# Moving the shared expert's last hidden-block high part from the scalar engine to the vector engine, with new semaphore bookkeeping

A Trainium2 kernel in raw Bass, reviewed for correctness before it was run.

## The reference

~~~python
import numpy as np
import jax
import jax.numpy as jnp
def _softmax(x, axis=-1):
    return jax.nn.softmax(x, axis=axis)
def _gelu(x):
    return jax.nn.gelu(x, approximate=True)
def _silu(x):
    return jax.nn.silu(x)
def _sigmoid(x):
    return jax.nn.sigmoid(x)
def _layernorm(x, axis=-1, eps=1e-05):
    m = jnp.mean(x, axis=axis, keepdims=True)
    v = jnp.var(x, axis=axis, keepdims=True)
    return (x - m) / jnp.sqrt(v + eps)
def _scatter_add(tgt, idx, src, axis=0):
    return tgt.at[idx].add(src)
def _segment_sum(src, seg, n):
    return jax.ops.segment_sum(src, seg, n)
kernel_name = 'mk_seq_preln_d1_jaxref_r4_123956'
def setup_inputs(seed: int=0):
    np.random.seed(seed)
    _w = jnp.asarray
    def _L0_attn_setup():
        import jax, jax.numpy as jnp
        import numpy as np
        B, S, D, H = (4, 1024, 256, 16)
        DH = D // H
        key = jax.random.key(seed)
        ks = jax.random.split(key, 6)
        std = 0.02
        return {'hidden_states': jax.random.normal(ks[0], (B, S, D), jnp.float32), 'Wq': jax.random.normal(ks[1], (D, D), jnp.float32) * std, 'bq': jnp.zeros((D,), jnp.float32), 'Wqa': jax.random.normal(ks[2], (D, H), jnp.float32) * std, 'bqa': jnp.zeros((H,), jnp.float32), 'Wk': jax.random.normal(ks[3], (D, D), jnp.float32) * std, 'bk': jnp.zeros((D,), jnp.float32), 'Wka': jax.random.normal(ks[4], (D, H), jnp.float32) * std, 'bka': jnp.zeros((H,), jnp.float32), 'Wt': jax.random.normal(ks[5], (D, D), jnp.float32) * std, 'bt': jnp.zeros((D,), jnp.float32)}
    _L0_attn_in = _L0_attn_setup()
    def _L0_ffn_setup():
        import jax, jax.numpy as jnp
        import numpy as np
        D, H, O, E, TOPK = (256, 1024, 256, 8, 2)
        B, S = (4, 256)
        key = jax.random.key(seed)
        ks = jax.random.split(key, 12)
        std = 0.02
        return {'hidden_states': jax.random.normal(ks[0], (B, S, D), dtype=jnp.float32), 'norm_weight': jnp.ones((D,), dtype=jnp.float32), 'router_w': jax.random.normal(ks[1], (E, D), dtype=jnp.float32) * std, 'sw1': jax.random.normal(ks[2], (D, H), dtype=jnp.float32) * (1.0 / np.sqrt(D)), 'sb1': jnp.zeros((H,), dtype=jnp.float32), 'sw2': jax.random.normal(ks[3], (H, O), dtype=jnp.float32) * (1.0 / np.sqrt(H)), 'sb2': jnp.zeros((O,), dtype=jnp.float32), 'ew1': jax.random.normal(ks[4], (E, D, H), dtype=jnp.float32) * (1.0 / np.sqrt(D)), 'eb1': jnp.zeros((E, H), dtype=jnp.float32), 'ew2': jax.random.normal(ks[5], (E, H, O), dtype=jnp.float32) * (1.0 / np.sqrt(H)), 'eb2': jnp.zeros((E, O), dtype=jnp.float32)}
    _L0_ffn_in = _L0_ffn_setup()
    _d = {'L0_attn_hidden_states': _L0_attn_in['hidden_states'], 'L0_attn_Wq': _L0_attn_in['Wq'], 'L0_attn_bq': _L0_attn_in['bq'], 'L0_attn_Wqa': _L0_attn_in['Wqa'], 'L0_attn_bqa': _L0_attn_in['bqa'], 'L0_attn_Wk': _L0_attn_in['Wk'], 'L0_attn_bk': _L0_attn_in['bk'], 'L0_attn_Wka': _L0_attn_in['Wka'], 'L0_attn_bka': _L0_attn_in['bka'], 'L0_attn_Wt': _L0_attn_in['Wt'], 'L0_attn_bt': _L0_attn_in['bt'], 'L0_ffn_norm_weight': _L0_ffn_in['norm_weight'], 'L0_ffn_router_w': _L0_ffn_in['router_w'], 'L0_ffn_sw1': _L0_ffn_in['sw1'], 'L0_ffn_sb1': _L0_ffn_in['sb1'], 'L0_ffn_sw2': _L0_ffn_in['sw2'], 'L0_ffn_sb2': _L0_ffn_in['sb2'], 'L0_ffn_ew1': _L0_ffn_in['ew1'], 'L0_ffn_eb1': _L0_ffn_in['eb1'], 'L0_ffn_ew2': _L0_ffn_in['ew2'], 'L0_ffn_eb2': _L0_ffn_in['eb2']}
    _x0 = _d['L0_attn_hidden_states']
    _d['L0_attn_hidden_states'] = jax.random.normal(jax.random.fold_in(jax.random.key(seed), 1), (2, 2048, 256), dtype=_x0.dtype)
    del _x0
    return _d
def reference(L0_attn_hidden_states, L0_attn_Wq, L0_attn_bq, L0_attn_Wqa, L0_attn_bqa, L0_attn_Wk, L0_attn_bk, L0_attn_Wka, L0_attn_bka, L0_attn_Wt, L0_attn_bt, L0_ffn_norm_weight, L0_ffn_router_w, L0_ffn_sw1, L0_ffn_sb1, L0_ffn_sw2, L0_ffn_sb2, L0_ffn_ew1, L0_ffn_eb1, L0_ffn_ew2, L0_ffn_eb2):
    def _L0_attn_ref(hidden_states, Wq, bq, Wqa, bqa, Wk, bk, Wka, bka, Wt, bt):
        import jax, jax.numpy as jnp
        import numpy as np
        B, S, D, H = (4, 1024, 256, 16)
        DH = D // H
        b, s, dm = hidden_states.shape
        h = bqa.shape[0]
        dh = dm // h
        scale = 1.0 / np.sqrt(dh)
        mixed_q = hidden_states @ Wq + bq
        mixed_k = hidden_states @ Wk + bk
        q_score = (mixed_q @ Wqa + bqa) * scale
        q_w = jax.nn.softmax(q_score, axis=1)
        pooled_q = jnp.einsum('bsh,bshd->bhd', q_w, mixed_q.reshape(b, s, h, dh))
        pooled_q = pooled_q.reshape(b, 1, dm)
        mixed_qk = mixed_k * pooled_q
        k_score = (mixed_qk @ Wka + bka) * scale
        k_w = jax.nn.softmax(k_score, axis=1)
        pooled_k = jnp.einsum('bsh,bshd->bhd', k_w, mixed_qk.reshape(b, s, h, dh))
        wv = pooled_k[:, None, :, :] * mixed_q.reshape(b, s, h, dh)
        wv = wv.reshape(b, s, dm)
        return wv @ Wt + bt + mixed_q
    def _L0_ffn_ref(hidden_states, norm_weight, router_w, sw1, sb1, sw2, sb2, ew1, eb1, ew2, eb2):
        import jax, jax.numpy as jnp
        import numpy as np
        D, H, O, E, TOPK = (256, 1024, 256, 8, 2)
        B, S = (4, 256)
        b, s, d = hidden_states.shape
        var = jnp.mean(jnp.square(hidden_states), axis=-1, keepdims=True)
        normed = hidden_states * jax.lax.rsqrt(var + 1e-08) * norm_weight
        shared = jnp.maximum(normed @ sw1 + sb1, 0.0) @ sw2 + sb2
        flat = normed.reshape(-1, d)
        T = flat.shape[0]
        probs = jax.nn.sigmoid(flat @ router_w.T)
        scores, idx = jax.lax.top_k(probs, TOPK)
        w = scores / (jnp.sum(scores, axis=-1, keepdims=True) + 1e-06)
        comb = jnp.zeros((T, E), dtype=flat.dtype)
        comb = comb.at[jnp.arange(T)[:, None], idx].add(w)
        h = jnp.maximum(jnp.einsum('td,edh->teh', flat, ew1) + eb1[None, :, :], 0.0)
        eo = jnp.einsum('teh,eho->teo', h, ew2) + eb2[None, :, :]
        routed = jnp.einsum('teo,te->to', eo, comb)
        return shared + routed.reshape(b, s, -1)
    x = L0_attn_hidden_states
    x = x + _L0_attn_ref(_layernorm(x, axis=-1), L0_attn_Wq, L0_attn_bq, L0_attn_Wqa, L0_attn_bqa, L0_attn_Wk, L0_attn_bk, L0_attn_Wka, L0_attn_bka, L0_attn_Wt, L0_attn_bt)
    x = x + _L0_ffn_ref(_layernorm(x, axis=-1), L0_ffn_norm_weight, L0_ffn_router_w, L0_ffn_sw1, L0_ffn_sb1, L0_ffn_sw2, L0_ffn_sb2, L0_ffn_ew1, L0_ffn_eb1, L0_ffn_ew2, L0_ffn_eb2)
    return x
_drawn_inputs = setup_inputs
def setup_inputs(seed=0):
    import zlib
    import numpy as np
    out = dict(_drawn_inputs(seed))
    spreads = {'L0_attn_bq': (0.0, 0.1),
     'L0_attn_bqa': (0.0, 2.0),
     'L0_attn_bk': (0.0, 0.624),
     'L0_attn_bka': (0.0, 2.0),
     'L0_attn_bt': (0.0, 0.1),
     'L0_ffn_norm_weight': (1.0, 0.2),
     'L0_ffn_sb1': (0.0, 0.1),
     'L0_ffn_sb2': (0.0, 0.1),
     'L0_ffn_eb1': (0.0, 0.1),
     'L0_ffn_eb2': (0.0, 0.1)}
    factors = {'L0_attn_Wqa': 47.661, 'L0_attn_Wk': 25.165, 'L0_attn_Wka': 33.281, 'L0_attn_Wt': 5.296}
    for name, (base, spread) in spreads.items():
        noise = np.random.default_rng([zlib.crc32(name.encode()), seed]).standard_normal(out[name].shape)
        drawn = base * np.exp(spread * noise) if base else spread * noise
        out[name] = jnp.asarray(drawn.astype(out[name].dtype))
    for name, factor in factors.items():
        out[name] = (out[name] * factor).astype(out[name].dtype)
    return out
~~~

## The kernel before

This version passed the check below.

Parts that the change does not touch are left out, as marked.

~~~python
from contextlib import ExitStack
import numpy as np
import concourse.bass as bass
from concourse import mybir
ALU = mybir.AluOpType
ACT = mybir.ActivationFunctionType
F32 = mybir.dt.float32
F32R = mybir.dt.float32r
I32 = mybir.dt.int32
U32 = mybir.dt.uint32
X = mybir.AxisListType.X
P = 128
D, KD = 256, 2
H, MH = 1024, 8
E = 8
NH = 16
B, S = 2, 2048
T = B * S
NT = T // P
CH = 4
NC = NT // CH
ROWS = {"S": 4, "A": 4, "B": 2, "C": 1}
PATTERN = "ABACABACABCABACABACABCABABC"
NA, NBT, NCT = (PATTERN.count(k) for k in "ABC")
SLOTS = NA + NBT + NCT
UNITS = 4 * NA + 2 * NBT + NCT
ROW_B, ROW_C, ROW_END = 4 * NA * P, (4 * NA + 2 * NBT) * P, UNITS * P
SH = NT // 4
SA = 5
SZ = SH - SA
FIND = 2
CW = 72
NP = 2 * NT
PAIRS = 8
MAXU = T // P
W2 = KD * H
EPS_LN, EPS_RMS, EPS_W = 1e-5, 1e-8, 1e-6
SCALE = float(D // NH) ** -0.5
C_ID, C_TRI, C_ONE = 0, P, 2 * P
C_EYE = 3 * P
C_HM = C_EYE + KD * D
C_IOTA = C_HM + KD * NH
C_SCAN = C_IOTA + NT * E
C_THR = C_SCAN + E * NT
C_RHO = C_THR + E * MAXU
C_CUM = C_RHO + SLOTS * E
C_LANE = C_CUM + 3 * E
C_TILE = C_LANE + P
C_ROW = C_TILE + NP
C_HILO = C_ROW + 1
C_ALL = C_HILO + 1
A_WQ, A_WK, A_WT = 0, KD * D, 2 * KD * D
A_WQT, A_WKT = 3 * KD * D, 4 * KD * D
A_WQA = 5 * KD * D
A_WKA = A_WQA + KD * 32
A_BQ = A_WKA + KD * 32
A_BK = A_BQ + KD
A_RW = A_BK + KD
A_BQA = A_RW + KD * 32
A_BKA = A_BQA + 1
A_ALL = A_BKA + 1
def build(nc, x, consts, attn, norm, bt, wpack, b1pack, b2pack, out):
    with ExitStack() as ctx:
        def sb(name, shape, dt=F32):
            return ctx.enter_context(nc.sbuf_tensor(name, shape, dt))
        def ps(name, shape):
            return ctx.enter_context(nc.psum_tensor(name, shape, F32))
        def sem(name):
            return ctx.enter_context(nc.semaphore(name))
        zs = nc.dram_tensor("token_in", [T, D], F32).ap()
        ys = nc.dram_tensor("token_out", [2 * T, D], F32).ap()
        x_sb = sb("x_sb", [P, NT, D])
        with ExitStack() as experts:
            w3 = experts.enter_context(nc.sbuf_tensor("w3", [P, 2, W2], F32R))
# ... lines 75 to 105 left out
        whi, wlo = ([pair[:, i, :] for pair in wpair] for i in range(2))
        b1 = sb("b1", [P, 2, MH])
        b2 = sb("b2", [P, 2, D])
        b2s = sb("b2s", [P, D])
        with ExitStack() as routing:
            lane_hot = routing.enter_context(nc.sbuf_tensor("lane_hot", [P, 2, PAIRS, P], F32R))
# ... lines 112 to 122 left out
        place = late[:, 0:2 * NP].rearrange("p (s n) -> p s n", s=2)
        part = late[:, 2 * NP:4 * NP].bitcast(U32).rearrange("p (s n) -> p s n", s=2)
        found = late[:, 4 * NP:4 * NP + 3 * CW].rearrange("p (s c) -> p s c", s=3)
        yo = flat[:, 0:4 * D].rearrange("p (r d) -> p r d", r=4)
        with ExitStack() as early:
            z_sb = early.enter_context(nc.sbuf_tensor("z_sb", [P, NT, D], F32))
            att = early.enter_context(nc.sbuf_tensor("att", [P, A_ALL], F32))
            cpair = early.enter_context(nc.sbuf_tensor("cpair", [2, B, D], F32R))
            one2 = early.enter_context(nc.sbuf_tensor("one2", [2, P], F32R))
            stats = early.enter_context(nc.sbuf_tensor("stats", [P, NT, 6], F32))
            ssum, sdif, sm2, mean, var, vare, rstd, nmr = (
                early.enter_context(nc.sbuf_tensor(name, [P, NT], F32))
                for name in ("ssum", "sdif", "sm2", "mean", "var", "vare", "rstd", "nmr"))
            gk = early.enter_context(nc.sbuf_tensor("gk", [P, KD, B, 32], F32))
            pool_sb = early.enter_context(nc.sbuf_tensor("pool_sb", [P, B, KD, NH], F32))
        xhl = sb("xhl", [P, KD, 2, 512], F32R)
        hid = sb("hid", [P, 4, 512])
        hhi = sb("hhi", [P, MH * 512], F32R)
        hlo = sb("hlo", [P, MH * 512], F32R)
        RING = 4
        ring = [xT[:, r].rearrange("p k n -> p (k n)").rearrange("p (k t d) -> p k t d", k=2, t=2) for r in range(RING)]
        spot = w[:, 2].rearrange("p s n -> p (s n)")
        HOT = PAIRS * CW
        value_hot = [spot[:, 2 * i * HOT:2 * (i + 1) * HOT].rearrange("p (n s c) -> p n s c", s=2, c=CW) for i in range(2)]
        unit_hot = [spot[:, (4 + i) * HOT:(5 + i) * HOT].rearrange("p (n c) -> p n c", c=CW) for i in range(2)]
        psT = ps("psT", [P, 2, 512])
        psU = ps("psU", [P, 4, 512])
        psD = ps("psD", [P, 2, 512])
        ident = cst[:, C_ID:C_ID + P]
# ... lines 152 to 179 left out
        C_POOL, C_HEAD = 0, D
        C_FOLD = C_HEAD + KD * NH
        C_MAX, C_SUM, C_SB = C_FOLD + KD * 32, C_FOLD + KD * 32 + 1, C_FOLD + KD * 32 + 2
        x_loaded = [sem(f"x_loaded{c}") for c in range(NC)]
        cst_loaded, att_loaded, bt_loaded = sem("cst_loaded"), sem("att_loaded"), sem("bt_loaded")
        raw_loaded = [sem("raw_loaded0"), sem("raw_loaded1")]
        b_loaded = [sem("b_loaded0"), sem("b_loaded1")]
        w_hi = [sem("w1_hi"), sem("w2_hi")]
        w_lo = [sem("w1_lo"), sem("w2_lo")]
        xhi_ready, xlo_ready = sem("xhi_ready"), sem("xlo_ready")
        hhi_ready, hlo_ready, rank_read = sem("hhi_ready"), sem("hlo_ready"), sem("rank_read")
        xin_loaded = [sem("xin_loaded0"), sem("xin_loaded1")]
        z_stored = [sem(f"z_stored{i}") for i in range(3)]
        unit_hot_ready, lane_hot_ready, value_hot_ready = sem("unit_hot_ready"), sem("lane_hot_ready"), sem("value_hot_ready")
        found_ps = sem("found_ps")
        y_stored = [sem(f"y_stored{r}") for r in range(4)]
        idx_ready = sem("idx_ready")
        bias_loaded = sem("bias_loaded")
        half_added, bias_added = sem("half_added"), sem("bias_added")
        dve_step, pool_step = sem("dve_step"), sem("pool_step")
        var_ready, rstd_ready = sem("var_ready"), sem("rstd_ready")
        nmr_ready, xn_even, xn_odd = sem("nmr_ready"), sem("xn_even"), sem("xn_odd")
        xnT_ps, xnT_ready = sem("xnT_ps"), sem("xnT_ready")
        fold_ps, fold_sb = sem("fold_ps"), sem("fold_sb")
        rowmax_ready, rowmaxT_ps, headmax_ready = sem("rowmax_ready"), sem("rowmaxT_ps"), sem("headmax_ready")
        max_ps = sem("max_ps")
        score_ps, bias_ready, prob_ready = sem("score_ps"), sem("bias_ready"), sem("prob_ready")
        pooled_div, pooledT_ps = sem("pooled_div"), sem("pooledT_ps")
        rsum_ready, probT_ps, probT_ready = sem("rsum_ready"), sem("probT_ps"), sem("probT_ready")
        pooled_ps, pooled_sb = sem("pooled_ps"), sem("pooled_sb")
        headed_ps, headed_sb = sem("headed_ps"), sem("headed_sb")
        mix_ready, m_ps, m_ready, crow_ready = sem("mix_ready"), sem("m_ps"), sem("m_ready"), sem("crow_ready")
        proj_ps, x1_ready = sem("proj_ps"), sem("x1_ready")
        var2_ready, zscale_ready = sem("var2_ready"), sem("zscale_ready")
        z_even, z_odd, zT_ps, zT_ready = sem("z_even"), sem("z_odd"), sem("zT_ps"), sem("zT_ready")
        nmr2_ready = sem("nmr2_ready")
        logits_sb, lgT_ps = sem("logits_sb"), sem("lgT_ps")
        logits_ps, el_ready, onehot_ready = sem("logits_ps"), sem("el_ready"), sem("onehot_ready")
        rank_ps, routed = sem("rank_ps"), sem("routed")
        up_ps, hid_ready, down_done, out_done = sem("up_ps"), sem("hid_ready"), sem("down_done"), sem("out_done")
        blkT_ps = sem("blkT_ps")
        combined_half = sem("combined_half")
        token_rows = [sem(f"token_rows{r}") for r in range(RING)]
        combined, out_stored = sem("combined"), sem("out_stored")
        kinds = "S" * SA + PATTERN + "S" * SZ
        NG = len(kinds)
        nrow = [ROWS[k] for k in kinds]
        G0 = [sum(2 * r for r in nrow[:g]) for g in range(NG + 1)]
        Q0 = [sum(nrow[:g]) for g in range(NG + 1)]
        use = [min(max(g - SA + 1, 0), SLOTS + 1) for g in range(NG)]
        nth = [kinds[:g].count(kinds[g]) for g in range(NG)]
        slot_of = [nth[g] + {"A": 0, "B": NA, "C": NA + NBT}[kinds[g]] for g in range(SA, SA + SLOTS)]
        unit_of = [{"A": 4 * nth[g], "B": 4 * NA + 2 * nth[g], "C": 4 * NA + 2 * NBT + nth[g]}[kinds[g]]
                   for g in range(SA, SA + SLOTS)]
        casts = [sum(2 * nrow[f] for f in range(g) if kinds[f] in "BC") for g in range(NG)]
        QX = Q0[SA + SLOTS] - Q0[SA]
        rows_of_side = [sum(nrow[SA + i] for i in range(j + 1) if i % 2 == j % 2) for j in range(SLOTS)]
        block = ctx.enter_context(nc.Block())
        @block.sync
        def _(sp):
            def load_x(c):
                sp.dma_start(x_sb[:, c * CH:(c + 1) * CH, :],
                             x_rows[:, c * CH:(c + 1) * CH, :]).then_inc(x_loaded[c], 16)
            load_x(0)
            load_x(1)
            sp.dma_start(cst[:, :], consts).then_inc(cst_loaded, 16)
            load_x(2)
            load_x(3)
            sp.dma_start(att[:, :], attn).then_inc(att_loaded, 16)
            sp.dma_start(nw[:, :], norm).then_inc(att_loaded, 16)
            for c in range(4, NC):
                load_x(c)
            sp.dma_start(bt_bc[:, :], bt.to_broadcast([P, D])).then_inc(bt_loaded, 16)
            def matrix(u, h, e):
                if u >= 1:
                    sp.wait_ge(w_lo[h], u)
                src = wpack[e] if isinstance(e, int) else wpack[bass.ds(e, 1)].rearrange("a p n -> (a p) n")
                sp.dma_start(raw[:, h, :], src[:, h * W2:(h + 1) * W2]).then_inc(raw_loaded[h], 16)
            def biases(u, e):
                if isinstance(e, int):
                    one, two = b1pack[e], b2pack[e:e + 1, :]
                else:
                    one, two = b1pack[bass.ds(e, 1)].rearrange("a p n -> (a p) n"), b2pack[bass.ds(e, 1), :]
                sp.dma_start(b1[:, u % 2, :], one).then_inc(b_loaded[u % 2], 16)
                sp.dma_start(b2[:, u % 2, :], two.to_broadcast([P, D])).then_inc(b_loaded[u % 2], 16)
            matrix(0, 0, E)
            matrix(0, 1, E)
            biases(0, E)
            sp.dma_start(b2s[:, :], b2pack[E:E + 1, :].to_broadcast([P, D])).then_inc(bias_loaded, 16)
            for c in range(NC):
                sp.wait_ge(z_even, 2 * (c + 1))
                sp.wait_ge(z_odd, 2 * (c + 1))
                sp.dma_start(zs_rows[:, c * CH:(c + 1) * CH, :],
                             z_sb[:, c * CH:(c + 1) * CH, :]).then_inc(z_stored[0 if c < 2 else 1 if c < 4 else 2], 16)
            def store_rows(n):
                t = 2 * n
                sp.wait_ge(combined, 2 * n + 2)
# ... lines 277 to 297 left out
            for r in range(4):
                sp.wait_ge(y_stored[r], 16 * len(range(r, QX, 4)))
            sp.wait_ge(w_lo[1], SLOTS + 2)
            for n in range(NT // 2):
# ... lines 302 to 311 left out
        def _(pool):
# ... lines 313 to 340 left out
            for j in range(3):
                for q in range(nrow[SA + j]):
                    gather(j, q)
            for j in range(SLOTS):
                if j + 3 < SLOTS:
                    for q in range(nrow[SA + j + 3]):
                        gather(j + 3, q)
                for q in range(nrow[SA + j]):
                    scatter(j, q)
        @block.tensor
        def _(pe):
# ... lines 352 to 384 left out
            def score(i):
# ... lines 386 to 391 left out
                for k in range(KD):
                    for g in range(4):
                        n = 4 * b + g
                        last = mm(psU[32 * g:32 * g + 32, b, :], aq[:, k, :] if r == 0 else bk_[:, b, k, :],
                                  xT[:, n, k, :], start=(k == 0), stop=(k == KD - 1))
                last.then_inc(score_ps, 1)
# ... lines 398 to 406 left out
            def turn_probs(i):
                b = i % B
                pe.wait_ge(prob_ready, i + 1)
                for j in range(4):
                    last = nc.tensor.transpose(psU[:, 2 + b, j * P:(j + 1) * P], prob[:, b, j * P:(j + 1) * P], ident)
                last.then_inc(probT_ps, 1)
            def pool_rows(i):
# ... lines 414 to 436 left out
            def mix(b):
                pe.wait_ge(mix_ready, b + 1)
                for k in range(KD):
                    for n in range(KD):
                        mm(psU[:, b, k * D:(k + 1) * D], wqT[:, n, k * P:(k + 1) * P], gt[:, b, n, :],
                           start=(n == 0), stop=(n == KD - 1))
                for n in range(KD):
# ... lines 444 to 446 left out
            def project(q):
# ... lines 448 to 454 left out
                for tt in range(2):
                    t = 2 * q + tt
                    dst = psU[:, proj_bank[q], tt * D:(tt + 1) * D]
                    for k in range(KD):
                        mm(dst, xT[:, t // 4, k, t % 4 * P:(t % 4 + 1) * P], mt[:, b, k, :], start=(k == 0), stop=False)
# ... lines 460 to 471 left out
            def router(b):
                pe.wait_ge(zT_ready, (b + 1) * NT // 4)
                for k in range(KD):
                    for g in range(4):
                        n = 4 * b + g
                        last = mm(psD[32 * g:32 * g + 32, b, :], rwT[:, k, :], xT[:, n, k, :],
                                  start=(k == 0), stop=(k == KD - 1))
                last.then_inc(logits_ps, 1)
            def project_chunk(c):
                project(2 * c)
                project(2 * c + 1)
            def turn_chunk(c):
                turn_z(2 * c)
                turn_z(2 * c + 1)
            def ranks():
                pe.wait_ge(onehot_ready, 1)
                ohf = oh[:].rearrange("p t e -> p (t e)")
                mm(psD[:, 1, 0:NT * E], tri, ohf, start=True, stop=True)
                mm(psD[:, 1, NT * E:2 * NT * E], ones, ohf, start=True, stop=True).then_inc(rank_ps, 1)
            def turn(j):
                pe.wait_ge(xin_loaded[j % 2], 16 * rows_of_side[j])
                if j == 0:
                    pe.wait_ge(idx_ready, 1)
                for q in range(nrow[SA + j]):
                    for k in range(KD):
                        last = nc.tensor.transpose(psT[:, k, q * P:(q + 1) * P], xin[:, j % 2, q, k * P:(k + 1) * P], ident)
                last.then_inc(blkT_ps, 1)
            def find(i):
                pe.wait_ge(lane_hot_ready, i + 1)
                pe.wait_ge(value_hot_ready, i + 1)
                for n in range(PAIRS):
                    last = mm(psT[:, 0, 0:2 * CW], lane_hot[:, i % 2, n, :],
                              value_hot[i % 2][:, n].rearrange("p s c -> p (s c)"),
                              start=(i == 0 and n == 0), stop=(i == NP // PAIRS - 1 and n == PAIRS - 1))
                last.then_inc(found_ps, 1)
            def up(g, slot, groups=None):
                pe.wait_ge(xhi_ready, g + 1)
                rows, per = nrow[g] * P, 4 // nrow[g]
                for j in groups or range(2 * nrow[g]):
                    n = G0[g] + j
                    if n >= 4:
                        pe.wait_ge(hid_ready, n - 3)
                    for i in range(per):
                        acc = psU[:, n % 4, i * rows:(i + 1) * rows]
                        cols = [slice(k * H + (j * per + i) * P, k * H + (j * per + i + 1) * P) for k in range(KD)]
                        for k in range(KD):
                            mm(acc, whi[slot][:, cols[k]], xhl[:, k, 0, 0:rows], start=(k == 0), stop=False)
                        for k in range(KD):
                            mm(acc, wlo[slot][:, cols[k]], xhl[:, k, 0, 0:rows], start=False, stop=False)
                        if j == 0 and i == 0:
                            pe.wait_ge(xlo_ready, g + 1)
                        for k in range(KD):
                            last = mm(acc, whi[slot][:, cols[k]], xhl[:, k, 1, 0:rows], start=False, stop=(k == KD - 1))
                    last.then_inc(up_ps, 1)
            def down(g, slot):
                rows = nrow[g] * P
                for q in range(nrow[g]):
                    n = Q0[g] + q
                    if n >= 2:
                        pe.wait_ge(out_done, n - 1)
                    if n == 1:
                        pe.wait_ge(rank_read, 1)
                    acc = psD[:, n % 2, :].rearrange("p (s n) -> p s n", s=2)
                    for c in range(MH):
                        if q == 0 and c * rows % 512 == 0:
                            if nrow[g] == 4:
                                pe.wait_ge(hid_ready, G0[g] + c + 1)
                            else:
                                pe.wait_ge(hhi_ready, casts[g] + c * rows // 512 + 1)
                        part = slice(c * rows + q * P, c * rows + (q + 1) * P)
                        mm(acc, hhi[:, part], wpair[slot][:, :, c * D:(c + 1) * D], start=(c == 0), stop=False)
                    for c in range(MH):
                        if q == 0 and c * rows % 512 == 0:
                            pe.wait_ge(hlo_ready, G0[g] + c * rows // 512 + 1)
                        part = slice(c * rows + q * P, c * rows + (q + 1) * P)
                        col = slice(c * D, (c + 1) * D)
                        last = mm(acc[:, 1, :], hlo[:, part], whi[slot][:, col], start=False, stop=(c == MH - 1))
                    last.then_inc(down_done, 1)
                    if g == FIND:
                        find(2 + q)
                    if g == FIND + 1 and q >= 2:
                        find(4 + q)
            pe.wait_ge(cst_loaded, 16)
            for q in range(4):
                turn_rows(q)
            fold_query()
            for q in range(4, 8):
                turn_rows(q)
            score(0)
            turn_rows(8)
            turn_rows(9)
            turn_rows(10)
            turn_rows(11)
            turn_max(0)
            turn_rows(12)
            turn_rows(13)
            spread_max(0)
            turn_probs(0)
            turn_rows(14)
            turn_rows(15)
            pool_rows(0)
            score(1)
            turn_pooled(0)
            project_pooled(0)
            turn_max(1)
            fold_key(0)
            spread_max(1)
            score(2)
            turn_probs(1)
            turn_max(2)
            pool_rows(1)
# ... lines 583 to 619 left out
            for r in range(2):
# ... lines 621 to 623 left out
                last.then_inc(lgT_ps, 1)
            for g in range(NG):
                u = use[g]
                pe.wait_ge(w_lo[0], u + 1)
                up(g, 2 * u % 4, range(4, 8) if g == 0 else None)
# ... lines 629 to 638 left out
        def _(act):
# ... lines 640 to 657 left out
            def exponentials(i):
                b = i % B
                act.wait_ge(bias_ready, i + 1)
                nc.scalar.activation(prob[:, b, :], psU[:, b, :], ACT.Exp, bias=small[:, b, 4:5], scale=SCALE,
                                     accum_out=small[:, b, 5:6]).then_inc(prob_ready, 1)
            def probs_out(i):
                act.wait_ge(probT_ps, i + 1)
                nc.scalar.activation(eT[:, i % B].rearrange("p i g h -> p (i g h)"), psU[:, 2 + i % B, :],
                                     copy).then_inc(probT_ready, 1)
            def pooled_out(i):
# ... lines 668 to 671 left out
            def mix_out(b):
                act.wait_ge(m_ps, b + 1)
                nc.scalar.activation(mt[:, b].rearrange("p k n -> p (k n)"), psU[:, b, :], copy).then_inc(m_ready, 1)
            def z_out(q):
                act.wait_ge(zT_ps, q + 1)
# ... lines 677 to 683 left out
            def turned_hi(g):
                rows = nrow[g] * P
                if kinds[g] == "S":
                    if g:
                        act.wait_ge(up_ps, G0[g])
                    else:
                        act.wait_ge(z_stored[0], 32)
                    for k in range(KD):
                        last = nc.scalar.activation(xhl[:, k, 0, :], xT[:, nth[g], k, :], copy)
                else:
                    act.wait_ge(blkT_ps, g - SA + 1)
                    for k in range(KD):
                        last = nc.scalar.activation(xhl[:, k, 0, 0:rows], psT[:, k, 0:rows], copy, scale=nw[:, k:k + 1])
                last.then_inc(xhi_ready, 1)
            exponentials(0)
# ... lines 699 to 706 left out
            pooled_out(1)
            exponentials(2)
            probs_out(2)
            pooled_out(2)
            mix_out(0)
            exponentials(3)
            probs_out(3)
            pooled_out(3)
            for c in range(NC):
                if c == 2:
                    mix_out(1)
                act.wait_ge(nmr2_ready, c + 1)
                for t in range(c * CH + 1, (c + 1) * CH, 2):
                    nc.scalar.activation(z_sb[:, t, :], x_sb[:, t, :], ACT.Identity, bias=nmr[:, t:t + 1],
                                         scale=zscale[:, t:t + 1]).then_inc(z_odd, 1)
                z_out(2 * c)
                z_out(2 * c + 1)
                if c == NC // 2:
                    logits_out(0)
                if c == NC - 2:
                    turned_hi(0)
            logits_out(1)
            def row_values(i):
                act.wait_ge(unit_hot_ready, i + 1)
                nc.scalar.activation(value_hot[i % 2][:, :, 0, :], unit_hot[i % 2].bitcast(F32), copy,
                                     scale=cst[:, C_ROW:C_ROW + 1]).then_inc(value_hot_ready, 1)
            def hidden(g):
                u, rows, per = use[g], nrow[g] * P, 4 // nrow[g]
                act.wait_ge(b_loaded[u % 2], 32 * (u // 2 + 1))
                if g == 0:
                    act.wait_ge(z_stored[1], 32)
                    act.wait_ge(z_stored[2], 64)
                for j in range(2 * nrow[g]):
                    n = G0[g] + j
                    act.wait_ge(up_ps, n + 1)
                    if n >= 4:
                        act.wait_ge(hlo_ready, n - 3)
                    for i in range(per):
                        m = j * per + i
                        acc = psU[:, n % 4, i * rows:(i + 1) * rows]
                        last = nc.scalar.activation(hid[:, n % 4, i * rows:(i + 1) * rows], acc, ACT.Relu,
                                                    bias=b1[:, u % 2, m:m + 1])
                        if rows == 512:
                            last = nc.scalar.activation(hhi[:, j * 512:(j + 1) * 512], acc, ACT.Relu,
                                                        bias=b1[:, u % 2, m:m + 1])
                    last.then_inc(hid_ready, 1)
            for r in range(2):
                act.wait_ge(lgT_ps, r + 1)
                nc.scalar.activation(
                    pr[:, r * 16:(r + 1) * 16, :].rearrange("p (g i) e -> p i g e", g=4),
                    psT[:, r, :].rearrange("p (i g e) -> p i g e", i=4, g=4)[:, :, :, 0:E],
                    ACT.Exp, scale=-1.0).then_inc(el_ready, 1)
            for g in range(NG):
                hidden(g)
                if g == FIND:
                    row_values(2)
                if g + 1 < NG:
                    turned_hi(g + 1)
                if g == FIND:
                    row_values(3)
                    row_values(4)
                    row_values(5)
                if g == FIND - 1:
                    row_values(0)
                    row_values(1)
                if g == FIND + 1:
                    row_values(6)
                    row_values(7)
                    act.wait_ge(found_ps, NP // PAIRS)
                if g == 0:
                    act.wait_ge(rank_ps, 1)
                    nc.scalar.activation(posm[:], psD[:, 1, 0:NT * E].rearrange("p (t e) -> p e t", e=E), copy)
                    nc.scalar.activation(tot[:], psD[:, 1, NT * E:2 * NT * E].rearrange("p (t e) -> p e t", e=E),
                                         copy).then_inc(rank_read, 1)
                if g + 1 < NG and use[g + 1] > use[g]:
                    u = use[g + 1]
                    if g == SA - 1:
                        split_hi(0, u, 2 * u % 4)
                        act.wait_ge(xlo_ready, RING)
                    else:
                        act.wait_ge(down_done, Q0[g])
                    split_hi(1, u, (2 * u + 1) % 4)
                    if u + 1 <= SLOTS + 1:
                        act.wait_ge(up_ps, G0[g + 1])
                        split_hi(0, u + 1, 2 * (u + 1) % 4)
        @block.vector
        def _(dve):
# ... lines 794 to 798 left out
            V = nc.vector
# ... lines 800 to 823 left out
            def row_max(i):
                dve.wait_ge(score_ps, i + 1)
                V.tensor_reduce(small[:, i % B, 1:2], psU[:, i % B, :], X, ALU.max).then_inc(rowmax_ready, 1)
            def head_max(i):
                dve.wait_ge(rowmaxT_ps, i + 1)
                V.tensor_reduce(mrow[0:1, i % B, :], psD[0:1, i % B, 0:P].rearrange("p (g h) -> p h g", g=4), X,
                                ALU.max).then_inc(headmax_ready, 1)
            def softmax_bias(i):
                b = i % B
# ... lines 833 to 909 left out
            def project_chunk(c):
                for q in (2 * c, 2 * c + 1):
                    dve.wait_ge(proj_ps, q + 1)
                    pair = x_sb[:, 2 * q:2 * q + 2, :]
                    V.tensor_tensor(pair, psU[:, (0, 2)[q % 2] if q < NT // 4 else (1, 3, 0, 2)[q % 4], :]
                                    .rearrange("p (t n) -> p t n", t=2), pair, ALU.add).then_inc(x1_ready, 1)
                    dve.wait_ge(x1_ready, q + 1)
# ... lines 917 to 928 left out
            def turned_lo(g):
                dve.wait_ge(xhi_ready, g + 1)
                rows = nrow[g] * P
                for k in range(KD):
                    if kinds[g] == "S":
                        last = V.tensor_tensor(xhl[:, k, 1, :], xT[:, nth[g], k, :], xhl[:, k, 0, :].bitcast(F32), ALU.subtract)
                    else:
                        last = V.scalar_tensor_tensor(xhl[:, k, 1, 0:rows], psT[:, k, 0:rows], nw[:, k:k + 1],
                                                      xhl[:, k, 0, 0:rows].bitcast(F32), ALU.mult, ALU.subtract)
                last.then_inc(xlo_ready, 1)
            V.tensor_copy(one2[:], ones[0:2, :])
            split_lo(0, 0, 0)
            reciprocal_sum(0)
            row_max(1)
            add_groups(0)
            pooled_query(0)
            head_max(1)
            folded_key(0)
            softmax_bias(1)
            row_max(2)
            head_max(2)
            reciprocal_sum(1)
            softmax_bias(2)
            add_groups(1)
            split_lo(1, 0, 1)
            pooled_query(1)
            reciprocal_sum(2)
            folded_key(1)
            add_groups(2)
            row_max(3)
            pooled_key(0)
            head_max(3)
            bias_row(0)
            softmax_bias(3)
            project_chunk(0)
            reciprocal_sum(3)
            project_chunk(1)
            add_groups(3)
            normalise_chunk(0)
            project_chunk(2)
            pooled_key(1)
            normalise_chunk(1)
            project_chunk(3)
            bias_row(1)
            normalise_chunk(2)
            for c in range(4, NC + 1):
                if c < NC:
                    project_chunk(c)
                normalise_chunk(c - 1)
            turned_lo(0)
            def hidden(g):
                for j in range(2 * nrow[g]):
                    n = G0[g] + j
                    part = slice(j * 512, (j + 1) * 512)
                    dve.wait_ge(hid_ready, n + 1)
                    if nrow[g] < 4:
                        V.tensor_copy(hhi[:, part], hid[:, n % 4, :]).then_inc(hhi_ready, 1)
                        dve.wait_ge(hhi_ready, casts[g] + j + 1)
                    V.tensor_tensor(hlo[:, part], hid[:, n % 4, :], hhi[:, part].bitcast(F32),
                                    ALU.subtract).then_inc(hlo_ready, 1)
            def out_rows_of(g, q):
                n, u = Q0[g] + q, use[g]
                acc = psD[:, n % 2, :].rearrange("p (s n) -> p s n", s=2)
                if kinds[g] == "S":
                    row = x_sb[:, 4 * nth[g] + q, :]
                    if g > SA:
                        dve.wait_ge(bias_added, NT)
                    dve.wait_ge(down_done, n + 1)
                    V.tensor_tensor(row, acc[:, 0, :], row, ALU.add).then_inc(half_added, 1)
                else:
                    y = n - Q0[SA]
                    row = yo[:, y % 4, :]
                    dve.wait_ge(b_loaded[u % 2], 32 * (u // 2 + 1))
                    dve.wait_ge(down_done, n + 1)
                    if y >= 4:
                        dve.wait_ge(y_stored[y % 4], 16 * (y // 4))
                    V.tensor_tensor(row, acc[:, 0, :], b2[:, u % 2, :], ALU.add).then_inc(half_added, 1)
                dve.wait_ge(half_added, n + 1)
                V.tensor_tensor(row, acc[:, 1, :], row, ALU.add).then_inc(out_done, 1)
            def half_lo(h, u, n):
                half = slice(n * W2 // 2, (n + 1) * W2 // 2)
                slot = (2 * u + h) % 4
                dve.wait_ge(w_hi[h], 2 * u + n + 1)
                last = V.tensor_tensor(wlo[slot][:, half], raw[:, h, half], whi[slot][:, half].bitcast(F32), ALU.subtract)
                if n:
                    last.then_inc(w_lo[h], 1)
            def finish(g):
                u = use[g] + 1
                fresh = g + 1 < NG and use[g + 1] == u
                ahead = fresh and u + 1 <= SLOTS + 1
                if g + 1 < NG:
                    turned_lo(g + 1)
                if nrow[g] == 4:
                    if g == SA - 1:
                        half_lo(0, u, 0)
                        half_lo(0, u, 1)
                    out_rows_of(g, 0)
                    if fresh:
                        half_lo(1, u, 0)
                    out_rows_of(g, 1)
# ... lines 1029 to 1034 left out
                    out_rows_of(g, 3)
                    if kinds[g] == "A":
                        shared_bias(nth[g])
                else:
                    half_lo(1, u, 0)
                    half_lo(1, u, 1)
                    for q in range(nrow[g]):
                        out_rows_of(g, q)
                    if ahead:
# ... lines 1044 to 1055 left out
            def best(src, row, onehot):
                link(V.tensor_reduce(top[:, row, :], src[:], X, ALU.max))
                link(V.tensor_tensor(ra[:], src[:], over_e(top[:, row, :]), ALU.is_equal))
                link(V.scalar_tensor_tensor(line(ra), line(ra), -float(E), iota.rearrange("p t e -> p (t e)"),
# ... lines 1060 to 1094 left out
            def places():
                link(V.tensor_scalar(ends[:, 0, :], cum[:, 0, :], 4.0 * P, None, ALU.mult))
                link(V.tensor_scalar(base[:, 0:1], ends[:, 0, E - 1:E], float(ROW_B), None, ALU.max))
                link(V.tensor_scalar(ends[:, 1, :], cum[:, 1, :], 2.0 * P, base[:, 0:1], ALU.mult, ALU.add))
                link(V.tensor_scalar(base[:, 1:2], ends[:, 1, E - 1:E], float(ROW_C), None, ALU.max))
                link(V.tensor_scalar(ends[:, 2, :], cum[:, 2, :], float(P), base[:, 1:2], ALU.mult, ALU.add))
                V.tensor_scalar(base[:, 2:3], ends[:, 1, E - 1:E], float(ROW_C - 2 * P), float(ROW_B - 2 * P - ROW_C),
# ... lines 1102 to 1147 left out
            def lane_and_unit():
                whole = pos[:].rearrange("p k t -> p (k t)")
                units, rest = part[:, 0, :], part[:, 1, :]
                V.tensor_scalar(units, whole, 7, None, ALU.logical_shift_right)
                link(V.tensor_scalar(rest, whole, P - 1, None, ALU.bitwise_and))
# ... lines 1153 to 1206 left out
            def combine(n, summed):
                r = n % RING
                dve.wait_ge(token_rows[r], 32 * (n // RING + 1))
                dve.wait_ge(out_done, Q0[SA + SLOTS] + max(0, 2 * n + 2 - 4 * SA) if summed else 4 * SA)
                for k in range(2):
                    for i in range(2):
# ... lines 1213 to 1217 left out
            done = 0
            for g in range(SA + SLOTS, NG):
                hidden(g)
                if g + 1 < NG:
                    turned_lo(g + 1)
                for q in range(4):
                    if 2 * done > 4 * nth[g] + q:
                        dve.wait_ge(combined, 4 * nth[g] + q + 1)
                    out_rows_of(g, q)
                    while done < NT // 2 and done < 2 * (4 * (g - SA - SLOTS) + q + 1):
                        combine(done, 2 * done + 2 <= 4 * nth[g] + q + 1)
                        done += 1
def constants():
# ... lines 1231 to 1238 left out
    c[:, C_IOTA:C_IOTA + NT * E] = np.tile(np.arange(E), NT)
    c[:, C_SCAN:C_SCAN + E * NT] = np.tile(np.arange(NT) > 0, E)
    c[:, C_THR:C_THR + E * MAXU] = np.tile(np.arange(MAXU) * P, E)
    first = np.concatenate([np.arange(NA) * 4 * P, ROW_B + np.arange(NBT) * 2 * P, ROW_C + np.arange(NCT) * P])
    c[:, C_RHO:C_RHO + SLOTS * E] = np.repeat(first, E)
    c[:, C_CUM:C_CUM + 3 * E] = np.tile(np.arange(E) > 0, 3)
# ... lines 1245 to 1251 left out
def kernel(**inputs):
# ... lines 1253 to 1255 left out
    A, F = "L0_attn_", "L0_ffn_"
# ... lines 1257 to 1280 left out
    for name, v in arrays.items():
        v = np.ascontiguousarray(v)
        feeds["in_" + name] = v
        args.append(nc.dram_tensor("in_" + name, v.shape, mybir.dt.from_np(v.dtype), kind="ExternalInput").ap())
    out = nc.dram_tensor("out", (B, S, D), F32, kind="ExternalOutput").ap()
# ... lines 1286 to 1288 left out
~~~

## The change

In each shared-expert group the scalar engine evaluates every hidden block twice from PSUM, once into `hid` and once rounded into `hhi`. The change gives the rounded copy of the last block (`j == 7`) to the vector engine, which computes bias and ReLU straight from `psU` with one `tensor_scalar` while the scalar engine produces `hid`. A flat table `by_dve` and its prefix sums `casts` tell the tensor engine, for each block, whether to wait on `hhi_ready` or `hid_ready`. The aim is a shorter tail between the last up-projection and the down-projection.

~~~diff
--- before.py
+++ after.py
@@ -230,9 +230,10 @@
         nth = [kinds[:g].count(kinds[g]) for g in range(NG)]
         slot_of = [nth[g] + {"A": 0, "B": NA, "C": NA + NBT}[kinds[g]] for g in range(SA, SA + SLOTS)]
         unit_of = [{"A": 4 * nth[g], "B": 4 * NA + 2 * nth[g], "C": 4 * NA + 2 * NBT + nth[g]}[kinds[g]]
                    for g in range(SA, SA + SLOTS)]
-        casts = [sum(2 * nrow[f] for f in range(g) if kinds[f] in "BC") for g in range(NG)]
+        by_dve = [kinds[g] in "BC" or kinds[g] == "S" and j == 7 for g in range(NG) for j in range(2 * nrow[g])]
+        casts = [sum(by_dve[:n]) for n in range(len(by_dve) + 1)]
         QX = Q0[SA + SLOTS] - Q0[SA]
         rows_of_side = [sum(nrow[SA + i] for i in range(j + 1) if i % 2 == j % 2) for j in range(SLOTS)]
         block = ctx.enter_context(nc.Block())
         @block.sync
@@ -510,8 +511,10 @@
                 for j in groups or range(2 * nrow[g]):
                     n = G0[g] + j
                     if n >= 4:
                         pe.wait_ge(hid_ready, n - 3)
+                        if nrow[g] == 4 and by_dve[n - 4]:
+                            pe.wait_ge(hhi_ready, casts[n - 3])
                     for i in range(per):
                         acc = psU[:, n % 4, i * rows:(i + 1) * rows]
                         cols = [slice(k * H + (j * per + i) * P, k * H + (j * per + i + 1) * P) for k in range(KD)]
                         for k in range(KD):
@@ -533,12 +536,13 @@
                         pe.wait_ge(rank_read, 1)
                     acc = psD[:, n % 2, :].rearrange("p (s n) -> p s n", s=2)
                     for c in range(MH):
                         if q == 0 and c * rows % 512 == 0:
-                            if nrow[g] == 4:
-                                pe.wait_ge(hid_ready, G0[g] + c + 1)
+                            n512 = G0[g] + c * rows // 512
+                            if by_dve[n512]:
+                                pe.wait_ge(hhi_ready, casts[n512 + 1])
                             else:
-                                pe.wait_ge(hhi_ready, casts[g] + c * rows // 512 + 1)
+                                pe.wait_ge(hid_ready, n512 + 1)
                         part = slice(c * rows + q * P, c * rows + (q + 1) * P)
                         mm(acc, hhi[:, part], wpair[slot][:, :, c * D:(c + 1) * D], start=(c == 0), stop=False)
                     for c in range(MH):
                         if q == 0 and c * rows % 512 == 0:
@@ -745,9 +749,9 @@
                         m = j * per + i
                         acc = psU[:, n % 4, i * rows:(i + 1) * rows]
                         last = nc.scalar.activation(hid[:, n % 4, i * rows:(i + 1) * rows], acc, ACT.Relu,
                                                     bias=b1[:, u % 2, m:m + 1])
-                        if rows == 512:
+                        if rows == 512 and not by_dve[n]:
                             last = nc.scalar.activation(hhi[:, j * 512:(j + 1) * 512], acc, ACT.Relu,
                                                         bias=b1[:, u % 2, m:m + 1])
                     last.then_inc(hid_ready, 1)
             for r in range(2):
@@ -979,12 +983,18 @@
             def hidden(g):
                 for j in range(2 * nrow[g]):
                     n = G0[g] + j
                     part = slice(j * 512, (j + 1) * 512)
+                    if kinds[g] == "S" and by_dve[n]:
+                        dve.wait_ge(up_ps, n + 1)
+                        dve.wait_ge(b_loaded[use[g] % 2], 32 * (use[g] // 2 + 1))
+                        V.tensor_scalar(hhi[:, part], psU[:, n % 4, :], b1[:, use[g] % 2, j:j + 1], 0.0, ALU.add,
+                                        ALU.max).then_inc(hhi_ready, 1)
                     dve.wait_ge(hid_ready, n + 1)
                     if nrow[g] < 4:
                         V.tensor_copy(hhi[:, part], hid[:, n % 4, :]).then_inc(hhi_ready, 1)
-                        dve.wait_ge(hhi_ready, casts[g] + j + 1)
+                    if by_dve[n]:
+                        dve.wait_ge(hhi_ready, casts[n + 1])
                     V.tensor_tensor(hlo[:, part], hid[:, n % 4, :], hhi[:, part].bitcast(F32),
                                     ALU.subtract).then_inc(hlo_ready, 1)
             def out_rows_of(g, q):
                 n, u = Q0[g] + q, use[g]
~~~

## The check

The check is the build for the chip, then a run in the instruction-level simulator with its race detector on. The run must end, and the outputs must be finite and agree with the reference within bounds. The ways it can end:

A. it passes
B. a data race: two accesses to the same memory (SBUF, PSUM or DRAM) that nothing orders, a PSUM bank conflict among them
C. a semaphore race: a wait that different increments can meet, or an increment or clear that is not ordered with a wait and can change what the wait sees
D. deadlock or hang: instructions wait on each other for ever, whether the build finds the cycle, the simulator stops, or the run times out
E. NaN or inf turns up in an output or on the way
F. wrong values: finite, but they differ from the reference by more than the check allows
G. a read of memory that was never written or still holds another tile's data, or an access out of bounds
H. the build refuses the kernel: no space, an operand or instruction that the hardware rules do not allow, or a check of the builder such as low-precision accumulation
I. the chip stops the program with an error

## The review, before the run

**PSUM bank `psU[:, n % 4, :]`, the riskiest place.**
- For an S group at `j == 7`, ACT waits `act.wait_ge(up_ps, n + 1)` (and `hlo_ready >= n - 3`), then reads the whole bank into `hid`.
- DVE now waits `dve.wait_ge(up_ps, n + 1)` and `b_loaded`, then reads the same bank on all 128 partitions in `V.tensor_scalar(hhi[:, part], psU[:, n % 4, :], ...)`.
- The wait `dve.wait_ge(hid_ready, n + 1)` comes after that read, so it does not order it. ACT never waits on `hhi_ready`.
- The first case is g = 0, n = 7, bank 3. It recurs in all eight S groups (SA = 5, SZ = 3).

The Trainium skill's PSUM page says two engines must not touch one bank and quadrant at the same time. It counts a ScalarE read against a VectorE read as a collision that returns wrong data. By the engine pages' cost figures, ACT's pass over 512 columns takes about 0.7 µs and DVE's about 0.66 µs. If both are parked on `up_ps`, the same increment releases them and the reads overlap almost entirely. If PE is ahead, ACT starts block 7 when `hid_ready` for block 6 fires, and DVE starts after one subtract. No line excludes overlap in either case.

In the code shown before the change, ACT and DVE reads of a shared bank were ordered. `turned_lo` waits `xhi_ready` before reading `psT`. `exponentials` waits `bias_ready`, which follows `row_max`. B and C casts read `hid` in SBUF.

**PE overwriting `psU`: safe.** Block n+4 waits `hid_ready >= n + 1` and, through `by_dve[n - 4]`, `hhi_ready >= casts[n + 1]`. The guard `nrow[g] == 4` suffices because an S group is followed only by S or by the leading A. B and C casts read `hid`, so they need no such guard.

**Counts: safe.** `by_dve` is flat in the order of `G0[g] + j`. `casts[n + 1]` counts increments through block n. Only DVE increments `hhi_ready`, in program order. The total is 8·4 + 7·2 + 8 = 54. In `down`, `c * rows // 512` gives j = 0..7 for S and A, 0..3 for B, and 0..1 for C.

**`hhi` reuse: safe on the visible order.** DVE's write of part 7 follows `up_ps >= n + 1`. The previous `down` must already precede this `up` on PE, because ACT's writes to `hhi` rely on that same order. An earlier ACT write of part 7 in an A group reaches DVE through `hid_ready`. A later ACT write follows PE's `hhi_ready` wait and then `up_ps`. DVE waits `hhi_ready` before its own read.

**`b1`: probably safe.** DVE is a new reader, guarded by `b_loaded`. The `biases` call that refills that half also overwrites `b2`, which DVE reads in `out_rows_of`. Its wait, which is not shown, should therefore cover DVE's output step, later than this read. If it waits only on `hid_ready`, this is a second race.

**Deadlock: none found.** DVE's new step needs only `up_ps` and the biases. ACT's block 7 needs `hlo_ready` from block 3. PE's extra waits concern earlier blocks.

**Numerics and operands: safe.** The bias column is `j:j+1` = 7, which matches m because `per` = 1. Add then max with 0.0 equals ReLU with bias. `hlo` is taken from the actual `hhi`, so the split still sums to `hid`. There is one PSUM input, a [P, 1] scalar and an immediate. DVE already writes F32R tiles elsewhere.

The doubt left is whether the detector reports two unordered reads of one bank, since as plain data they do not conflict.

Chances: A 33%, B 57%, C 2%, D 2%, E 1%, F 2%, G 1%, H 1%, I 1%.

Forecast: B

## The result

The version failed with a data race.

~~~text
PsumBankConflict: PSUM bank conflict (core 0): DVE READ(psU) and the earlier Activation READ(psU) both use PSUM bank 5, partitions 0-31, and nothing orders them: the earlier instruction is Activation instruction #119 and engine DVE is only synchronized with Activation instructions through #118. Two engines may not access one 2048-byte PSUM bank within the same 32-partition quadrant at the same time, reads included and whether or not their bytes overlap (here partitions 0-127 on Activation and 0-127 on DVE): the bank is one single-ported RAM per partition and the hardware does not arbitrate. On trn2 the NEFF runs to completion and NRT reports TRAINIUM_NC_ERROR_TYPE_PSUM_COLLISION (NRT_EXEC_COMPLETED_WITH_ERR, code 1004), a colliding read can return corrupted data and a colliding Activation or DVE write is mostly dropped; measured for every pairing of a PE write, an Activation read or write and a DVE read or write in one block, clean across quadrants and across banks. Order the two with a semaphore wait, or put them on different banks. (neuron-cc's scheduler fences such pairs, in a pass concourse does not run; Tile serializes the accesses to each PSUM bank.)
Prior Instruction I-6954 : ACT Activation wait:S[hlo_ready]>=4 out=[dt.float32@hid_set+1536:[[2048, 128], [1, 512]]] in=[dt.float32@psU_set+1536:[[2048, 128], [1, 512]], dt.float32@b1_set+7:[[16, 128], [1, 1]], 1, 0] func=ActivationFunctionType.Relu  update:S[hid_ready]++1
Current Instruction I-8738 : DVE TensorScalarPtr wait:S[b_loaded0]>=32 out=[dt.float32r@hhi_set+3584:[[4096, 128], [1, 512]]] in=[dt.float32@psU_set+1536:[[2048, 128], [1, 512]], dt.float32@b1_set+7:[[16, 128], [1, 1]], 0] op0=AluOpType.add reverse0=False op1=AluOpType.max reverse1=False apply_transpose=False is_tensor_scalar_addr=False is_scalar_tensor_tensor=False is_tensor_tensor_scan=False negate_second_output=False  update:S[hhi_ready]++1
~~~

## The repair

A later version passed the same check. Against the failing version:

~~~diff
--- before.py
+++ after.py
@@ -225,19 +225,19 @@
         NG = len(kinds)
         nrow = [ROWS[k] for k in kinds]
         G0 = [sum(2 * r for r in nrow[:g]) for g in range(NG + 1)]
         Q0 = [sum(nrow[:g]) for g in range(NG + 1)]
         use = [min(max(g - SA + 1, 0), SLOTS + 1) for g in range(NG)]
         nth = [kinds[:g].count(kinds[g]) for g in range(NG)]
         slot_of = [nth[g] + {"A": 0, "B": NA, "C": NA + NBT}[kinds[g]] for g in range(SA, SA + SLOTS)]
         unit_of = [{"A": 4 * nth[g], "B": 4 * NA + 2 * nth[g], "C": 4 * NA + 2 * NBT + nth[g]}[kinds[g]]
                    for g in range(SA, SA + SLOTS)]
-        by_dve = [kinds[g] in "BC" or kinds[g] == "S" and j == 7 for g in range(NG) for j in range(2 * nrow[g])]
+        by_dve = [kinds[g] in "BC" or kinds[g] == "S" and j % 4 == 3 for g in range(NG) for j in range(2 * nrow[g])]
         casts = [sum(by_dve[:n]) for n in range(len(by_dve) + 1)]
         QX = Q0[SA + SLOTS] - Q0[SA]
         rows_of_side = [sum(nrow[SA + i] for i in range(j + 1) if i % 2 == j % 2) for j in range(SLOTS)]
         block = ctx.enter_context(nc.Block())
         @block.sync
         def _(sp):
             def load_x(c):
                 sp.dma_start(x_sb[:, c * CH:(c + 1) * CH, :],
                              x_rows[:, c * CH:(c + 1) * CH, :]).then_inc(x_loaded[c], 16)
@@ -506,20 +506,18 @@
                               start=(i == 0 and n == 0), stop=(i == NP // PAIRS - 1 and n == PAIRS - 1))
                 last.then_inc(found_ps, 1)
             def up(g, slot, groups=None):
                 pe.wait_ge(xhi_ready, g + 1)
                 rows, per = nrow[g] * P, 4 // nrow[g]
                 for j in groups or range(2 * nrow[g]):
                     n = G0[g] + j
                     if n >= 4:
                         pe.wait_ge(hid_ready, n - 3)
-                        if nrow[g] == 4 and by_dve[n - 4]:
-                            pe.wait_ge(hhi_ready, casts[n - 3])
                     for i in range(per):
                         acc = psU[:, n % 4, i * rows:(i + 1) * rows]
                         cols = [slice(k * H + (j * per + i) * P, k * H + (j * per + i + 1) * P) for k in range(KD)]
                         for k in range(KD):
                             mm(acc, whi[slot][:, cols[k]], xhl[:, k, 0, 0:rows], start=(k == 0), stop=False)
                         for k in range(KD):
                             mm(acc, wlo[slot][:, cols[k]], xhl[:, k, 0, 0:rows], start=False, stop=False)
                         if j == 0 and i == 0:
                             pe.wait_ge(xlo_ready, g + 1)
@@ -978,27 +976,21 @@
             for c in range(4, NC + 1):
                 if c < NC:
                     project_chunk(c)
                 normalise_chunk(c - 1)
             turned_lo(0)
             def hidden(g):
                 for j in range(2 * nrow[g]):
                     n = G0[g] + j
                     part = slice(j * 512, (j + 1) * 512)
-                    if kinds[g] == "S" and by_dve[n]:
-                        dve.wait_ge(up_ps, n + 1)
-                        dve.wait_ge(b_loaded[use[g] % 2], 32 * (use[g] // 2 + 1))
-                        V.tensor_scalar(hhi[:, part], psU[:, n % 4, :], b1[:, use[g] % 2, j:j + 1], 0.0, ALU.add,
-                                        ALU.max).then_inc(hhi_ready, 1)
                     dve.wait_ge(hid_ready, n + 1)
-                    if nrow[g] < 4:
+                    if by_dve[n]:
                         V.tensor_copy(hhi[:, part], hid[:, n % 4, :]).then_inc(hhi_ready, 1)
-                    if by_dve[n]:
                         dve.wait_ge(hhi_ready, casts[n + 1])
                     V.tensor_tensor(hlo[:, part], hid[:, n % 4, :], hhi[:, part].bitcast(F32),
                                     ALU.subtract).then_inc(hlo_ready, 1)
             def out_rows_of(g, q):
                 n, u = Q0[g] + q, use[g]
                 acc = psD[:, n % 2, :].rearrange("p (s n) -> p s n", s=2)
                 if kinds[g] == "S":
                     row = x_sb[:, 4 * nth[g] + q, :]
                     if g > SA:
~~~

## Which parts matter

Each of these was run through the same check:

- only the part of the repair at lines 234 to 234 (from `by_dve = [kinds[g] in "BC" or kinds[g] == "S" and j == 7 for g in rang`) of the failing version: failed with a data race, as before
- only the part of the repair at lines 515 to 516 (from `if nrow[g] == 4 and by_dve[n - 4]:`) of the failing version: failed with a data race, as before
- only the part of the repair at lines 987 to 995 (from `if kinds[g] == "S" and by_dve[n]:`) of the failing version: passed the check

## Why

**The fault.** In a shared-expert group, block `j == 7` gained a second reader of its PSUM bank, and nothing ordered that reader against the first. The scalar engine still reads `acc = psU[:, n % 4, i * rows:(i + 1) * rows]` to produce `hid`. The vector engine now reads the same bank in `V.tensor_scalar(hhi[:, part], psU[:, n % 4, :], b1[:, use[g] % 2, j:j + 1], 0.0, ALU.add,`.

Within this block, ahead of that read, the vector engine waits only on `dve.wait_ge(up_ps, n + 1)` and on `b_loaded`. Both say that the bank and the bias are ready; neither says that the scalar engine has finished reading. The ordering wait, `dve.wait_ge(hid_ready, n + 1)`, stands below the read. In the other direction, no scalar-engine code shown waits on `hhi_ready`.

**The message in numbers.**
- The scalar instruction carries `wait:S[hlo_ready]>=4`. The code waits `hlo_ready` at `n - 3`, so n = 7.
- With G0[0] = 0 this is group 0, j = 7. The operand `b1_set+7` and the output `hhi_set+3584` (7 × 512) agree.
- The bank index is 7 % 4 = 3, which gives `psU_set+1536`. With two banks of `psT` in front, that is the reported bank 5.
- The vector engine's last wait on the scalar engine was `hid_ready >= 7`, for block 6. Hence it is synchronized "through #118", while the read of block 7 is #119.

**The repair.** The part at lines 987 to 995, applied alone, passed the check. It removes the `tensor_scalar` and makes `V.tensor_copy(hhi[:, part], hid[:, n % 4, :])` run for every block in `by_dve`, after `dve.wait_ge(hid_ready, n + 1)`. The vector engine then takes the value from SBUF. In the code shown the scalar engine is then the only reader of `psU` in these groups.

This cures the fault, because the second access to the bank is gone. It also keeps the scalar engine free of its second activation for that block. What it gives up is the concurrent evaluation, since the rounding now follows the `hid` activation.

**Parts that are not the cure.**
- Line 234, `j == 7` to `j % 4 == 3`, alone still failed with a data race. It gives the vector engine one more block per shared group.
- Lines 515 to 516, the removal of `pe.wait_ge(hhi_ready, casts[n - 3])`, alone still failed. After a shared group's block 7, that wait held the tensor engine back until the vector engine had read the bank. Once the vector engine does not read `psU`, it is unneeded, though keeping it passed.

Moving `dve.wait_ge(hid_ready, n + 1)` above the `tensor_scalar` would also order the two reads by the code (not run).

**Not settled.** The message describes only the first conflict, in group 0. That the other seven shared groups would conflict follows from the same code and is not shown. Whether the vector engine's new read of `b1` was safe against the bias DMA that later refills that half is not shown either; the repair removes that read too.

## On a chip

Yes, it could do harm: the Trainium skill's PSUM page reports that a ScalarE read and a VectorE read of one bank and quadrant, when they overlap, raise `PSUM_COLLISION` (status 1004) and mostly return wrong data to the readers. Nothing in the code keeps the two reads apart, and by the engine pages' cost figures each lasts roughly 0.7 µs, so overlap is likely, but this kernel was not run on a chip.

## The review in hindsight

The review named the fault, the block and the letter. The deciding step was placing the wait relative to the read: "The wait `dve.wait_ge(hid_ready, n + 1)` comes after that read, so it does not order it. ACT never waits on `hhi_ready`." It also gave "The first case is g = 0, n = 7, bank 3", which is the pair that the tool reported.

Its one weakness is the closing hedge. It left 33% for a pass on the doubt "whether the detector reports two unordered reads of one bank, since as plain data they do not conflict". The check's description lists a PSUM bank conflict among the data races, and the PSUM page, which the review had already cited, counts reads against reads. Those two together should have lowered that chance.

Its counts, such as the total of 54 increments on `hhi_ready`, fit the pattern string. The run with only lines 987 to 995 repaired kept the new `casts` table and tensor-engine waits and passed, which supports its finding that the bookkeeping was sound.

## What to carry to other kernels

When work on a PSUM result is split between the scalar and vector engines, check that one engine's read of the bank is ordered after the other's, even if both only read. A semaphore from the tensor engine that releases both readers orders each after the matmul but not against the other. Look at whether the wait on the other reader stands above or below the new read. Where one engine already copies the value to SBUF, letting the second engine work from that copy, after a wait on it, removes the second engine's access to the bank.
